# A change to a kernel

A Trainium2 kernel in Tile for eight cores. Each change is traced through the code before it is run; then its result is given, and at the end why.

## The kernel

This version passes the check below. Parts that the changes do not touch are left out, as marked.

~~~python
import numpy as np
import contextlib
import ml_dtypes
import concourse.bass as bass
from concourse import mybir
BF = mybir.dt.bfloat16
F32 = mybir.dt.float32
AF = mybir.ActivationFunctionType
ALU = mybir.AluOpType
AX = mybir.AxisListType
ALL8 = ("core_a", "core_b", "hbm")
G8 = [list(range(8))]
def input_shard_spec():
    return {
        "L0_ffn_Wg": (ALL8, None, None),
        "L0_ffn_Wu": (ALL8, None, None),
        "L0_ffn_Wd": (ALL8, None, None),
    }
def bc(ap, axis, n):
    sh = list(ap.shape)
    sh[axis] = n
    return ap.broadcast_to(sh)
def _consts():
# ... lines 24 to 26 left out
    cols, off = {}, 0
    parts = []
    def put(name, arr):
        nonlocal off
        m = np.zeros((128, arr.shape[1]), np.float32)
        m[: arr.shape[0]] = arr
        cols[name] = (off, arr.shape[1])
        off += arr.shape[1]
        parts.append(m)
    put("ident", np.eye(128))
    blkv = np.zeros((128, 2, 32))
    for hf in range(2):
# ... lines 39 to 48 left out
    for hf in range(2):
        rep[8 * hf + p // 16, hf, p] = 1
    put("rep", rep.reshape(32, 256))
    first = off
# ... lines 53 to 59 left out
    put("iota", np.tile(np.arange(32)[None, :], (128, 1)))
# ... lines 61 to 63 left out
BOUND_SQ = 225.0
def kernel(tc, ins, outs):
    nc = tc.nc
    V, S, T, P = nc.vector, nc.scalar, nc.tensor, nc.gpsimd
    ET = mybir.EngineType
    W = {k.replace("L0_xattn_", "").replace("L0_ffn_", ""): v for k, v in ins.items()}
    out = outs[0]
    blob, cols, nfirst = _consts()
    NB = blob.shape[1]
    cst_d = nc.inline_tensor(blob, name="cblob")
    wl_np = (np.arange(8)[None, :] < np.arange(8)[:, None]).astype(ml_dtypes.bfloat16)
    wl_d = nc.inline_tensor(wl_np, name="wltab")
    with contextlib.ExitStack() as es:
        cp = es.enter_context(tc.tile_pool(name="cp", bufs=1))
        wp = es.enter_context(tc.tile_pool(name="wp", bufs=2))
        ps_s = es.enter_context(tc.tile_pool(name="ps_s", bufs=2, space=bass.MemoryType.PSUM))
        ps_z = es.enter_context(tc.tile_pool(name="ps_z", bufs=1, space=bass.MemoryType.PSUM))
        ps_w = es.enter_context(tc.tile_pool(name="ps_w", bufs=2, space=bass.MemoryType.PSUM))
        ps_b = es.enter_context(tc.tile_pool(name="ps_b", bufs=1, space=bass.MemoryType.PSUM))
        es.enter_context(tc.manual_schedule(engines={ET.PE, ET.Activation, ET.DVE, ET.SP, ET.Pool}))
        def wps(shape, dt=F32):
            return ps_w.tile(shape, dt, tag="w", name="w")
        def bps_(shape, dt=F32):
            return ps_b.tile(shape, dt, tag="b", name="b")
        def sps(shape, dt=F32):
            return ps_s.tile(shape, dt, tag="s", name="s")
        def mm(out_, lhsT, rhs, start, stop):
            T.matmul(out_, lhsT, rhs, start=start, stop=stop, skip_group_check=True)
        ctx = ins["ctx_1024"]
        xj = ins["x"][:, :, :].rearrange("(i a r) t c -> r a t i c", r=8, a=2)
        xt = cp.tile([128, 2, 256], BF, name="xt")
        C = cp.tile([128, NB], BF, name="C")
        Wq_t = cp.tile([128, 2, 256], BF, name="Wq_t")
        Wcat = cp.tile([128, 4, 256], BF, name="Wcat")
        Wo_t = cp.tile([128, 2, 256], BF, name="Wo_t")
        braw = cp.tile([128, 8], BF, name="braw")
        nvr = cp.tile([1, 4, 16], BF, name="nvr")
        nvec = cp.tile([128, 4], BF, name="nvec")
        rows = cp.tile([1, 3, 256], BF, name="rows")
        yT = cp.tile([128, 4, 1536], BF, name="yT")
        yd = cp.tile([128, 128], BF, name="yd")
        wl = cp.tile([128, 8], BF, name="wl")
        Wr_t = cp.tile([128, 2, 33], BF, name="Wr_t")
        Wsg = cp.tile([128, 2, 704], BF, name="Wsg")
        Wsu = cp.tile([128, 2, 704], BF, name="Wsu")
        Wsd = cp.tile([88, 8, 256], BF, name="Wsd")
        Wg = cp.tile([128, 4, 2, 176], BF, name="Wg")
        Wu = cp.tile([128, 4, 2, 176], BF, name="Wu")
        Wd = cp.tile([88, 4, 2, 256], BF, name="Wd")
        def cc(name, rows_=128):
            o, n = cols[name]
            return C[0:rows_, o : o + n]
        vecs = ("qn_w", "qn_b", "kn_w", "kn_dca_w")
        for i in (0, 2):
            nc.scalar.dma_start(out=nvr[:, i, :], in_=W[vecs[i]][:].unsqueeze(0))
        for i in (3, 1):
            P.dma_start(out=nvr[:, i, :], in_=W[vecs[i]][:].unsqueeze(0))
        V.memset(xt[32:64], 0.0)
        V.memset(xt[96:128], 0.0)
        nc.scalar.dma_start(out=Wcat[:, 0, :], in_=W["Wk"][:, :])
        P.dma_start(out=Wcat[:, 1, :], in_=W["Wv"][:, :])
        pid_s = nc.sync.partition_id()
        pid_a = nc.scalar.partition_id()
        def load_y(j):
            src = ctx[bass.ds(pid_s + 8 * j, 1), :, :].rearrange("a t c -> (a t) c")
            nc.sync.dma_start_transpose(out=yT[:, j, 0:1408], in_=src[0:1408, :])
            nc.sync.dma_start_transpose(out=yT[:, j, 1408:1488], in_=src[1404:1484, :])
        load_y(0)
        for a in range(2):
            nc.scalar.dma_start(out=xt[64 * a : 64 * a + 56], in_=xj[bass.ds(pid_a, 1), a].rearrange("o t i c -> (o t) i c"))
        P.dma_start(out=C[:, 0:nfirst], in_=cst_d[:, 0:nfirst])
        P.dma_start(out=Wq_t[:], in_=W["Wq"][:, :].rearrange("(k p) n -> p k n", p=128))
        P.dma_start(out=rows[:, 0, :], in_=W["bq"][:].unsqueeze(0))
        for hf, nm in ((0, "bk"), (1, "bv")):
            b2 = W[nm][:].rearrange("(h two d) -> two h d", two=2, d=16)
            nc.sync.dma_start(out=braw[:, hf : hf + 1], in_=b2[0].unsqueeze(2))
        for i in range(4):
            P.dma_start(out=nvec[:, i : i + 1], in_=bc(W[vecs[i]][:].unsqueeze(0).unsqueeze(2), 0, 8))
        load_y(1)
        S.preload_act_table_set("natural_log_exp_and_others")
        V.memset(yT[:, :, 1488:1536], 0.0)
        eps6 = cp.tile([128, 1], F32, name="eps6")
        V.memset(eps6[:], 1e-6)
        eps5 = cp.tile([128, 1], F32, name="eps5")
        V.memset(eps5[:], 1e-5)
        onesr = cp.tile([1, 128], BF, name="onesr")
        V.memset(onesr[:], 1.0)
        onesf = cp.tile([1, 128], F32, name="onesf")
        V.memset(onesf[:], 1.0)
        V.memset(yd[:], 0.0)
        pid_v = nc.vector.partition_id()
        def late_loads_1():
            nc.sync.dma_start(out=Wcat[:, 2:4, :].rearrange("p a b -> p (a b)"), in_=W["Wkv_dca"][:, :])
            for j in range(4):
                nc.sync.dma_start(out=yd[32 * j : 32 * j + 16, :], in_=ctx[bass.ds(pid_s + 8 * j, 1), 1484:1500, :].rearrange("a t c -> (a t) c"))
            nc.sync.dma_start(out=rows[:, 2, :], in_=W["bkv_dca"][0:256].unsqueeze(0))
        def late_loads_2():
            load_y(2)
            nc.sync.dma_start(out=rows[:, 1, :], in_=W["bo"][:].unsqueeze(0))
            nc.sync.dma_start(out=Wo_t[:], in_=W["Wo"][:, :].rearrange("(k p) n -> p k n", p=128))
            for hf, nm in ((0, "bk"), (1, "bv")):
                b2 = W[nm][:].rearrange("(h two d) -> two h d", two=2, d=16)
                nc.sync.dma_start(out=braw[:, 4 + hf : 5 + hf], in_=b2[1].unsqueeze(2))
            bd = W["bkv_dca"][:].rearrange("(k p) -> p k", p=128)
            nc.sync.dma_start(out=braw[:, 6:8], in_=bd[:, 2:4])
        def late_loads_3():
            load_y(3)
            nc.sync.dma_start(out=C[:, nfirst:], in_=cst_d[:, nfirst:])
            nc.sync.dma_start(out=wl[:], in_=bc(wl_d[bass.ds(pid_s, 1), :], 0, 128))
            nc.sync.dma_start(out=Wr_t[:, :, 0:32], in_=W["Wr"][:, :].rearrange("(k p) n -> p k n", p=128))
            nc.sync.dma_start(out=Wr_t[:, :, 32:33], in_=W["Wse"][:, :].rearrange("(k p) n -> p k n", p=128))
        def late_loads_4():
            for e in range(4):
                nc.sync.dma_start(out=Wg[:, e], in_=W["Wg"][e].rearrange("(k p) n -> p k n", p=128))
                nc.sync.dma_start(out=Wu[:, e], in_=W["Wu"][e].rearrange("(k p) n -> p k n", p=128))
                nc.sync.dma_start(out=Wd[:, e], in_=W["Wd"][e].rearrange("(k p) n -> p k n", p=88))
            nc.sync.dma_start(out=Wsg[:], in_=W["Wsg"][:, :].rearrange("(k p) n -> p k n", p=128))
            nc.sync.dma_start(out=Wsu[:], in_=W["Wsu"][:, :].rearrange("(k p) n -> p k n", p=128))
            nc.sync.dma_start(out=Wsd[:], in_=W["Wsd"][:, :].rearrange("(k p) n -> p k n", p=88))
        nprod = cp.tile([1, 2, 2, 16], F32, name="nprod")
        nsq = cp.tile([1, 2, 2, 16], F32, name="nsq")
        nred = cp.tile([1, 6], F32, name="nred")
        flag_i = cp.tile([1, 1], mybir.dt.int32, name="flag_i")
        qab = cp.tile([128, 2, 2, 2], F32, name="qab")
        ffc = cp.tile([128, 1], F32, name="ffc")
        V.tensor_tensor(nprod[:], bc(nvr[:, 0:2, :].unsqueeze(2), 2, 2), bc(nvr[:, 2:4, :].unsqueeze(1), 1, 2), ALU.mult)
        V.tensor_tensor(nsq[:], nprod[:], nprod[:], ALU.mult)
        V.reduce_max(nred[:, 0:2], nsq[:, 0], axis=AX.X)
        V.reduce_sum(nred[:, 2:4], nsq[:, 1], axis=AX.X)
        V.reduce_max(nred[:, 4:5], nred[:, 0:4], axis=AX.X)
        V.tensor_scalar(flag_i[:], nred[:, 4:5], BOUND_SQ, None, op0=ALU.is_ge)
        V.tensor_scalar(nred[:, 5:6], nred[:, 4:5], BOUND_SQ, None, op0=ALU.is_lt)
        WKm = cp.tile([128, 16, 16], BF, name="WKm")
        WVm = cp.tile([128, 16, 16], BF, name="WVm")
        wc4 = Wcat[:, 0:2, :].rearrange("p a (h two d) -> p (a h) two d", two=2, d=16)
        wmean = cp.tile([128, 16], F32, name="wmean")
        for hf in range(2):
            h8 = slice(8 * hf, 8 * hf + 8)
            V.reduce_sum(wmean[:, h8], wc4[:, h8, 0, :], axis=AX.X)
            V.tensor_scalar(wmean[:, h8], wmean[:, h8], 1.0 / 16, None, op0=ALU.mult)
            V.tensor_tensor(WKm[:, h8], wc4[:, h8, 0, :], bc(wmean[:, h8].unsqueeze(2), 2, 16), ALU.subtract)
        P.tensor_copy(WVm[:], wc4[:, :, 1, :])
        csc = cp.tile([128, 3], F32, name="csc")
        o = cols["scol"][0]
        V.tensor_copy(csc[:], C[:, o : o + 3])
        ident = cc("ident")
        identf = cp.tile([128, 128], F32, name="identf")
        P.tensor_copy(identf[:], ident)
        Vball = cp.tile([128, 2, 12, 16, 32], BF, name="Vball")
        Vb = [Vball[:, i] for i in range(2)]
        bT = cp.tile([128, 2], F32, name="bT")
        qmask = cp.tile([128, 2, 4, 4], F32, name="qmask")
        st = cp.tile([128, 2, 6], F32, name="qst")
        mv = cp.tile([128, 2, 2], F32, name="qmv")
        rs = cp.tile([128, 2], F32, name="qrs")
        xln = cp.tile([128, 2, 256], BF, name="xln")
        xlT = cp.tile([128, 2, 2, 128], BF, name="xlT")
        def input_ln(i, norm=True):
            V.bn_stats(st[:, i], xt[:, i, :])
            V.bn_aggr(mv[:, i], st[:, i])
            S.activation(rs[:, i : i + 1], mv[:, i, 1:2], AF.Ln, bias=eps5[:])
            S.activation(rs[:, i : i + 1], rs[:, i : i + 1], AF.Exp, scale=-0.5)
            if norm:
                V.tensor_scalar(xln[:, i, :], xt[:, i, :], mv[:, i, 0:1], rs[:, i : i + 1], op0=ALU.subtract, op1=ALU.mult)
        def bias_cols():
            bps = wps([128, 2])
            mm(bps[:], cc("cent"), braw[:, 0:2], True, True)
            V.tensor_copy(bT[:], bps[:])
        qn = cp.tile([128, 2, 16, 16], F32, name="qn")
        QB = [cp.tile([128, 2, 4, 4, 56], BF if m == 0 else F32, name="QB%d" % m) for m in range(2)]
        hmq = cp.tile([128, 2, 2, 16], F32, name="hmq")
        tqs = cp.tile([128, 2, 2, 2, 64], F32, name="tqs")
        def coefs():
            fp = bps_([128, 1])
            mm(fp[:], onesf[0:1, :], nred[0:1, 5:6], True, True)
            V.tensor_copy(ffc[:], fp[:])
            V.scalar_tensor_tensor(qab[:, 1], bc(nvec[:, 0:2].unsqueeze(2), 2, 2), 0.25, bc(nvec[:, 2:4].unsqueeze(1), 1, 2), op0=ALU.mult, op1=ALU.mult)
            V.tensor_scalar(qab[:, 0], qab[:, 1], ffc[:, 0:1], None, op0=ALU.mult)
            m4 = bc(bc(cc("m4").unsqueeze(1).unsqueeze(1), 1, 2), 2, 4)
            V.tensor_tensor(qmask[:], bc(qab[:].rearrange("p g i m -> p g (i m)").unsqueeze(3), 3, 4), m4, ALU.mult)
        def xl_transpose(J, alloc):
            tp = alloc([128, 2, 128], BF)
            for k in range(2):
                T.transpose(tp[:, k, :], xln[:, J, 128 * k : 128 * k + 128], ident)
            V.tensor_copy(xlT[:, J], tp[:])
        def head_ln_1(dst, src, mm_, n):
            V.reduce_sum(mm_[:, 0], src, axis=AX.X)
            V.tensor_scalar(mm_[:, 0], mm_[:, 0], 1.0 / 16, None, op0=ALU.mult)
            V.tensor_tensor(dst, src, bc(mm_[:, 0].unsqueeze(2), 2, 16), ALU.subtract)
            sq = wp.tile([128, n, 16], F32, tag="hsq", name="hsq", bufs=1)
            S.activation(sq[:], dst, AF.Square)
            return sq
        def head_ln_2(dst, mm_, sq):
            vv = mm_[:, 1]
            V.reduce_sum(vv, sq[:], axis=AX.X)
            S.activation(vv, vv, AF.Ln, bias=eps6[:], scale=1.0 / 16)
            S.activation(vv, vv, AF.Exp, scale=-0.5)
            V.tensor_tensor(dst, dst, bc(vv.unsqueeze(2), 2, 16), ALU.mult)
        def build_q(m, j0, nj, h4, eng, plain=0):
            J = j0 // 2
            src = tqs[:, J, :, j0 % 2 : j0 % 2 + nj, 0:56]
            eng.tensor_scalar(QB[m][:, :, j0 : j0 + nj, h4, :], src, qmask[:, plain, m, h4 : h4 + 1], qmask[:, plain, 2 + m, h4 : h4 + 1], op0=ALU.mult, op1=ALU.add)
        def q_path(J, alloc):
            qps = alloc([128, 16, 16])
            q2 = qps[:].rearrange("p a b -> p (a b)")
            for k in range(2):
                mm(q2, xlT[:, J, k, :], Wq_t[:, k, :], k == 0, False)
            mm(q2, onesr[0:1, :], rows[:, 0, :], False, True)
            sq = head_ln_1(qn[:, J], qps[:], hmq[:, J], 16)
            yield
            head_ln_2(qn[:, J], hmq[:, J], sq)
            yield
            if J:
                yield
            tq = alloc([128, 2, 128])
            for k in range(2):
                T.transpose(tq[:, k, :], qn[:, J, 8 * k : 8 * k + 8, :].rearrange("p a b -> p (a b)"), identf[:])
            S.activation(tqs[:, J].rearrange("p k a t -> p k (a t)"), tq[:], AF.Copy)
            yield
        kst = {}
        def k_alloc(j):
            kst[j] = dict(
                kc=wp.tile([128, 2, 1536], BF, tag="kc", name="kc"),
                sq=wp.tile([128, 2, 1536], BF, tag="sq", name="sq", bufs=1),
            )
        def k_unit(j, c, hf, evac, sqeng, kp=None, nt=4):
            d = kst[j]
            cs = slice(512 * c, 512 * c + 512)
            if kp is None:
                kp = wps([128, 512])[:]
            w2 = WKm[:, 8 * hf : 8 * hf + 8, :].rearrange("p a b -> p (a b)")
            m = 128 // nt
            for q in range(nt):
                mm(kp[m * q : m * q + m], w2[:, m * q : m * q + m], yT[:, j, cs], True, True)
            kc, sq = d["kc"], d["sq"]
            if evac == "v":
                V.tensor_scalar(kc[:, hf, cs], kp, bT[:, hf : hf + 1], None, op0=ALU.add)
            else:
                S.activation(kc[:, hf, cs], kp, AF.Identity, bias=bT[:, hf : hf + 1])
            if sqeng == "p":
                P.tensor_tensor(sq[:, hf, cs], kc[:, hf, cs], kc[:, hf, cs], ALU.mult)
            elif sqeng == "v":
                V.tensor_tensor(sq[:, hf, cs], kc[:, hf, cs], kc[:, hf, cs], ALU.mult)
            else:
                S.activation(sq[:, hf, cs], kp, AF.Square, bias=bT[:, hf : hf + 1])
        def k_var(j, chunks, alloc=wps):
            d = kst[j]
            o_ = cols["blkv"][0]
            vp = alloc([128, 512])
            d["vp"] = vp
            for hf in range(2):
                for n_, c in enumerate(chunks):
                    mm(vp[32 * n_ : 32 * n_ + 32, :], C[:, o_ + 32 * hf : o_ + 32 * hf + 32], d["sq"][:, hf, 512 * c : 512 * c + 512], hf == 0, hf == 1)
        def k_rstd(j, chunks):
            d = kst[j]
            lnv = wp.tile([96, 512], F32, tag="lnv", name="lnv", bufs=1)
            rstd = wp.tile([96, 512], BF, tag="rstd", name="rstd")
            d["rstd"] = rstd
            r = 32 * len(chunks)
            S.activation(lnv[0:r], d["vp"][0:r], AF.Ln, bias=eps6[0:r, :])
            S.activation(rstd[0:r], lnv[0:r], AF.Exp, scale=-0.5)
        def k_rep(j, chunks):
            d = kst[j]
            d["rep"] = wp.tile([128, 2, 1536], BF, tag="rep", name="rep", bufs=1)
            for n_, c in enumerate(chunks):
                for hf in range(2):
                    src = d["rstd"][32 * n_ + 8 * hf : 32 * n_ + 8 * hf + 8, :]
                    nc.sync.dma_start(out=d["rep"][:, hf, 512 * c : 512 * c + 512], in_=bc(src.unsqueeze(1), 1, 16))
        def kn_alloc(j):
            kst[j]["kn"] = wp.tile([128, 2, 1536], BF, tag="kn", name="kn")
        def k_mul(j, c, hf, eng):
            d = kst[j]
            if "kn" not in d:
                kn_alloc(j)
            cs = slice(512 * c, 512 * c + 512)
            eng.tensor_tensor(d["kn"][:, hf, cs], d["kc"][:, hf, cs], d["rep"][:, hf, cs], ALU.mult)
        def v_unit(j, u, eng="v", nt=4):
            vb = Vb[j % 2]
            t = 2 * u
            vp = wps([128, 2, 256])
            for i in range(2):
                m = 128 // nt
                for q in range(nt):
                    mm(vp[m * q : m * q + m, i, :], yT[:, j, 128 * (t + i) + m * q : 128 * (t + i) + m * q + m], WVm[:].rearrange("p a b -> p (a b)"), True, True)
            vv = vp[:].rearrange("p u (h d) -> p u h d", d=16)
            if t < 10:
                if eng == "v":
                    V.tensor_copy(vb[:, t : t + 2, :, 0:16], vv)
                else:
                    S.activation(vb[:, t : t + 2, :, 0:16], vv, AF.Copy)
            else:
                V.tensor_copy(vb[:, t, :, 0:16], vv[:, 0])
                V.tensor_scalar(vb[:, t + 1, :, 0:16], vv[:, 1], csc[:, 1:2], None, op0=ALU.mult)
        def vinit(i, lo, hi):
            P.memset(Vb[i][:, lo:hi, :, 16:32], 1.0)
        def vinit_last(i):
            P.tensor_copy(Vb[i][:, 11, :, 16:32], bc(bc(csc[:, 1:2].unsqueeze(2), 1, 16), 2, 16))
        stile, ptile, ztile = {}, {}, {}
        def qk(j, t, shift=None):
            s = sps([128, 2, 512])
            stile[j, t] = s
            if shift:
                for rg in range(2):
                    mm(s[:, rg, 0:448], shift[0], shift[1 + rg], True, False)
            kn = kst[j]["kn"]
            for hf in range(2):
                for rg in range(2):
                    r = slice(64 * rg, 64 * rg + 64)
                    mm(s[:, rg, 224 * hf : 224 * hf + 224], kn[r, hf, 128 * t : 128 * t + 128], QB[0][r, hf, j].rearrange("p a b -> p (a b)"), not shift, True)
        def ex(j, t):
            p = wp.tile([128, 2, 448], BF, tag="p", name="p", bufs=4)
            ptile[j, t] = p
            S.activation(p[:], stile[j, t][:, :, 0:448], AF.Exp)
        def pv(j, t):
            vb, p = Vb[j % 2], ptile[j, t]
            if t == 0:
                ztile[j] = ps_z.tile([128, 4, 56], F32, tag="z", name="z")
            z = ztile[j]
            for i in range(4):
                rg, hf = i // 2, i % 2
                for g in range(4):
                    mm(z[32 * g : 32 * g + 32, i, :], vb[:, t, hf * 8 + rg * 4 + g, :], p[:, rg, 224 * hf + 56 * g : 224 * hf + 56 * g + 56], t == 0 and i == 0, t == 11)
        vd = cp.tile([128, 16, 32], F32, name="vd")
        kd = cp.tile([128, 16, 16], F32, name="kd")
        hmd = cp.tile([128, 2, 16], F32, name="hmd")
        ydT = cp.tile([128, 128], BF, name="ydT")
        kdT = cp.tile([128, 2, 128], F32, name="kdT")
        pd = cp.tile([128, 2, 448], F32, name="pd")
        def dca_prep():
            yp_ = bps_([128, 128], BF)
            T.transpose(yp_[:], yd[:], ident)
            V.tensor_copy(ydT[:], yp_[:])
            P.memset(vd[:, :, 16:32], 1.0)
            yield
            kv = bps_([128, 2, 256])
            mm(kv[:], ydT[:], Wcat[:, 2:4, :], True, False)
            mm(kv[:, 0, :], onesr[0:1, 0:128], rows[:, 2, :], False, True)
            V.tensor_copy(vd[:, :, 0:16], kv[:, 1, :].rearrange("p (h d) -> p h d", d=16))
            sq_ = head_ln_1(kd[:], kv[:, 0, :].rearrange("p (h d) -> p h d", d=16), hmd, 16)
# ... lines 403 to 405 left out
            yield
            kt = bps_([128, 2, 128])
            for k in range(2):
                T.transpose(kt[:, k, :], kd[:, 8 * k : 8 * k + 8, :].rearrange("p a b -> p (a b)"), identf[:])
            V.tensor_copy(kdT[:], kt[:])
            yield
        def dca_qk(rg):
            sd = bps_([128, 448])
            r = slice(64 * rg, 64 * rg + 64)
            for j in range(4):
                for hf in range(2):
                    mm(sd[32 * j : 32 * j + 32, 224 * hf : 224 * hf + 224], kdT[r, hf, 32 * j : 32 * j + 32], QB[1][r, hf, j].rearrange("p a b -> p (a b)"), True, True)
            return sd
        def dca_pv(z, j):
            r = slice(32 * j, 32 * j + 16)
            for i in range(4):
                rg, hf = i // 2, i % 2
                for g in range(4):
                    mm(z[32 * g : 32 * g + 32, i, :], vd[r, hf * 8 + rg * 4 + g, :], pd[r, rg, 224 * hf + 56 * g : 224 * hf + 56 * g + 56], True, True)
        zs = cp.tile([128, 2, 4, 128], F32, name="zs")
        cxd = cp.tile([128, 2, 256], F32, name="cxd")
        x1 = cp.tile([128, 2, 256], F32, name="x1")
        def startup():
            k_alloc(0)
            kp = [sps([128, 2, 512]) for _ in range(2)]
            bias_cols()
            k_unit(0, 0, 0, "a", "a", kp[0][:, 0, :], 1)
            input_ln(0)
            k_unit(0, 0, 1, "v", "v", kp[0][:, 1, :], 1)
            coefs()
            xl_transpose(0, bps_)
            q0 = q_path(0, bps_)
            next(q0)
            k_var(0, (0,))
            k_unit(0, 1, 0, "a", "p", kp[1][:, 0, :], 1)
            next(q0)
            k_rstd(0, (0,))
            k_unit(0, 1, 1, "a", "p", kp[1][:, 1, :], 1)
            kn_alloc(0)
            rp = sps([128, 2, 512])
            o_ = cols["rep"][0]
            for hf in range(2):
                mm(rp[:, hf, :], C[0:32, o_ + 128 * hf : o_ + 128 * hf + 128], kst[0]["rstd"][0:32, :], True, True)
            next(q0)
            for hf in range(2):
                V.tensor_tensor(kst[0]["kn"][:, hf, 0:512], kst[0]["kc"][:, hf, 0:512], rp[:, hf, :], ALU.mult)
            for h4 in range(4):
                build_q(0, 0, 1, h4, V)
            qk(0, 0)
            k_unit(0, 2, 0, "v", "p", None, 1)
            k_unit(0, 2, 1, "v", "v", None, 1)
            k_var(0, (1, 2))
            k_rstd(0, (1, 2))
            k_rep(0, (1, 2))
            late_loads_1()
            vinit(0, 0, 11)
            vinit_last(0)
            v_unit(0, 0)
            v_unit(0, 1)
            for h4 in range(4):
                build_q(0, 1, 1, h4, P)
            input_ln(1, False)
            P.memset(zs[:, :, :, 56:64], 1.0)
            P.memset(zs[:, :, :, 120:128], 1.0)
        startup()
        xBf = cp.tile([128, 2, 256], F32, name="xBf")
        wlo = cp.tile([128, 8, 128], BF, name="wlo")
        wlf = cp.tile([128, 8], F32, name="wlf")
        def chain(*gs):
            for g in gs:
                yield from g
        def q1_steps():
            V.tensor_scalar(xln[:, 1, :], xt[:, 1, :], mv[:, 1, 0:1], rs[:, 1:2], op0=ALU.subtract, op1=ALU.mult)
            yield
            xl_transpose(1, bps_)
            yield
            yield from q_path(1, bps_)
            for h4 in range(4):
                build_q(0, 2, 2, h4, P)
            for h4 in range(4):
                build_q(1, 0, 2, h4, P)
            for h4 in range(4):
                build_q(1, 2, 2, h4, P)
            yield
        def normalise(zsrc, dst, alloc):
            zt = alloc([128, 4, 4, 32])
            for i in range(4):
                T.transpose(zt[:, i].rearrange("p a b -> p (a b)"), zsrc[:, i, :], identf[:])
            rd = wp.tile([128, 4, 4], F32, tag="rd", name="rd")
            V.reciprocal(rd[:], zt[:, :, :, 16])
            V.tensor_tensor(
                dst.rearrange("p (hf rg g d) -> p rg hf g d", hf=2, rg=2, g=4),
                zt[:, :, :, 0:16].rearrange("p (rg hf) g d -> p rg hf g d", rg=2),
                bc(rd[:].rearrange("p (rg hf) g -> p rg hf g", rg=2).unsqueeze(4), 4, 16),
                ALU.mult,
            )
        def dca_rest():
            for rg in range(2):
                sd = dca_qk(rg)
                S.activation(pd[:, rg, :], sd[:], AF.Exp)
                yield
            for J in range(2):
                yield from dca_out(J)
        def dca_out(J):
            for a in range(2):
                zd = bps_([128, 4, 56])
                dca_pv(zd, 2 * J + a)
                V.tensor_copy(zs[:, 1, :, 64 * a : 64 * a + 56], zd[:])
                yield
            normalise(zs[:, 1], cxd[:, J, :], bps_)
            yield
        def bias_steps():
            bvf = cp.tile([128, 2], F32, name="bvf")
            V.tensor_tensor(bvf[:], braw[:, 4:6], braw[:, 6:8], ALU.add)
            bvs = cp.tile([128, 2, 2], BF, name="bvs")
# ... lines 521 to 530 left out
        def wlo_steps():
            V.tensor_copy(wlf[:], wl[:])
            for r in range(8):
                V.scalar_tensor_tensor(wlo[:, r, :], cc("same"), wlf[:, r : r + 1], cc("cross"), op0=ALU.mult, op1=ALU.add)
                if r % 2:
                    yield
        hb = cp.tile([128, 2, 288], BF, name="hb")
        hf32 = cp.tile([128, 256], F32, name="hf32")
        hl = cp.tile([128, 256], BF, name="hl")
        hTall = cp.tile([128, 2, 2, 128], BF, name="hTall")
        hlT = cp.tile([128, 2, 128], BF, name="hlT")
        sgate = cp.tile([128, 2], F32, name="sgate")
        wfull = cp.tile([128, 32], BF, name="wfull")
        ev = cp.tile([128, 8, 288], BF, name="ev")
        CT = cp.tile([128, 8, 128], BF, name="CT")
        base = cp.tile([128, 32], BF, name="base")
        xeT = cp.tile([128, 2, 128], BF, name="xeT")
        pw = cp.tile([32, 2, 128], BF, name="pw")
        flag2 = cp.tile([1, 1], mybir.dt.int32, name="flag2")
        flag3 = cp.tile([1, 1], mybir.dt.int32, name="flag3")
        act = cp.tile([88, 2, 8, 128], BF, name="act")
        am = cp.tile([88, 2, 128], BF, name="am")
        ye = cp.tile([128, 256], BF, name="ye")
        yall = cp.tile([128, 8, 256], BF, name="yall")
        fin = cp.tile([128, 2, 256], BF, name="fin")
        fall = cp.tile([128, 2, 8, 256], BF, name="fall")
        def take_z(j):
            a = j % 2
            V.tensor_copy(zs[:, 0, :, 64 * a : 64 * a + 56], ztile[j][:])
        def post(J, alloc):
            cf = wp.tile([128, 256], F32, tag="cf", name="cf", bufs=1)
            normalise(zs[:, 0], cf[:], alloc)
            V.tensor_tensor(cf[:], cf[:], cxd[:, J, :], ALU.add)
            cs_ = wp.tile([128, 2, 256], BF, tag="cs", name="cs", bufs=1)
# ... lines 565 to 571 left out
            cT = wp.tile([128, 4, 128], BF, tag="cT", name="cT", bufs=1)
# ... lines 573 to 578 left out
            st2 = wp.tile([128, 6], F32, tag="st2", name="st2")
            mv2 = wp.tile([128, 2], F32, tag="mv2", name="mv2")
# ... lines 581 to 583 left out
            r2 = wp.tile([128, 1], F32, tag="r2", name="r2")
# ... lines 585 to 595 left out
        def gate(lcol, J, scale):
            e1 = wp.tile([128, 1], F32, tag="e1", name="e1")
            V.tensor_scalar(e1[:], lcol, -80.0, None, op0=ALU.max)
            S.activation(e1[:], e1[:], AF.Exp, scale=-1.0)
            V.tensor_scalar(e1[:], e1[:], 1.0, 1.0 / scale, op0=ALU.add, op1=ALU.mult)
            V.reciprocal(sgate[:, J : J + 1], e1[:])
        def choose(J, alloc):
# ... lines 603 to 612 left out
            lg = wp.tile([128, 33], F32, tag="lg", name="lg")
            V.tensor_copy(lg[:], lp[:])
            m8 = wp.tile([128, 8], F32, tag="m8", name="m8")
# ... lines 616 to 622 left out
            nm = wp.tile([128, 2], F32, tag="nm", name="nm")
            V.tensor_scalar(nm[:, 0:1], m8[:, 0:1], -1.0, None, op0=ALU.mult)
            e_ = wp.tile([128, 32], F32, tag="e_", name="e_")
# ... lines 626 to 635 left out
        def route(J, alloc):
            mk = ev[:, :, 256:288]
            mo = wp.tile([128, 9, 4], BF, tag="mo", name="mo")
# ... lines 639 to 641 left out
            ng = wp.tile([128, 8, 4], F32, tag="ng", name="ng")
# ... lines 643 to 653 left out
            sel = wp.tile([128, 32, 32], BF, tag="sel", name="sel", bufs=1)
# ... lines 655 to 671 left out
            if J == 0:
                bt = wp.tile([128, 32], F32, tag="bt", name="bt")
# ... lines 674 to 677 left out
                mn = wp.tile([1, 1], F32, tag="mn", name="mn")
# ... lines 679 to 682 left out
        def glu(dst, gp, up, silu):
            n = gp.shape[-1]
            th = wp.tile([88, 512], F32, tag="th", name="th", bufs=2)
            if silu:
                S.activation(th[:, 0:n], gp, AF.Silu)
            else:
                S.activation(th[:, 0:n], gp, AF.Tanh, scale=0.5)
                V.scalar_tensor_tensor(th[:, 0:n], th[:, 0:n], 1.0, gp, op0=ALU.add, op1=ALU.mult)
            V.tensor_tensor(dst, th[:, 0:n], up, ALU.mult)
        def cmat(alloc):
            exm = cc("expand", 32)
            for q in range(2):
# ... lines 695 to 697 left out
                wbs = wp.tile([128, 4, 128], F32, tag="wbs", name="wbs", bufs=1)
# ... lines 699 to 724 left out
        def combine(J, alloc):
            cpz = alloc([128, 256])
            for k in range(8):
                T.matmul(cpz[:], CT[:, k, :], yall[:, k, :], start=(k == 0), stop=(k == 7))
            V.tensor_tensor(x1[:, J, :], cpz[:], x1[:, J, :], ALU.add)
            yield
        def shared_mm(J, f0, nf, gu):
            for i, w_ in enumerate((Wsg, Wsu)):
                for f in range(nf):
                    for k in range(2):
                        mm(gu[0:88, i, 128 * f : 128 * f + 128], w_[:, k, 88 * (f0 + f) : 88 * (f0 + f) + 88], hTall[:, J, k, :], k == 0 and f == 0 and (i == 0 or nf == 4), k == 1)
        def shared_glu(J, f0, nf, gu, silu):
            glu(act[:, J, f0 : f0 + nf, :].rearrange("p a b -> p (a b)"), gu[0:88, 0, 0 : 128 * nf], gu[0:88, 1, 0 : 128 * nf], silu)
        def shared_down(J, alloc):
            sp = alloc([128, 256])
            for f in range(8):
                T.matmul(sp[:], act[:, J, f, :], Wsd[:, f, :], start=(f == 0), stop=(f == 7))
            V.scalar_tensor_tensor(fin[:, J, :], sp[:], sgate[:, J : J + 1], x1[:, J, :], op0=ALU.mult, op1=ALU.add)
        oj = out[:, :, :].rearrange("(i a r) t c -> a i t r c", r=8, a=2)
        def put_out(J):
            with tc.collective(replica_groups=G8, shared_outs=[fall[:, J]], sems=1) as cl:
                (rsem,) = cl.sems
                cl.remote_dma_broadcast_einops(fall[:, J], fin[:, J, :], remote_sem=rsem, repeat="R p f -> S p R f")
                cl.wait_inc(rsem, 16, acquire=[fall[:, J]])
            for a in range(2):
                nc.sync.dma_start(out=oj[a, J], in_=fall[64 * a : 64 * a + 56, J])
        def shared_steps(J, alloc):
            for f0 in range(0, 8, 2):
                gu = alloc([88, 2, 256])
                shared_mm(J, f0, 2, gu)
                shared_glu(J, f0, 2, gu, False)
                yield
        def slow_attention():
            kst.clear()
            ones_b = cp.tile([128, 128], BF, name="ones_b")
# ... lines 760 to 768 left out
            m_ = cp.tile([128, 4, 4], F32, name="m_")
            dm = cp.tile([128, 2, 4, 112], BF, name="dm")
            def scr():
                return wp.tile([128, 448], F32, tag="p", name="mx", bufs=4)
            def col_max(src, nj):
                tm = bps_([112, 4, 128])
                for c in range(4):
                    T.transpose(tm[:, c, :], src[:, 112 * c : 112 * c + 112], identf[:])
                if nj == 1:
                    V.reduce_max(m_[0:112, :, 0], tm[:], axis=AX.X)
                else:
                    V.reduce_max(m_[0:112], tm[:].rearrange("p c (j k) -> p c j k", j=4)[:, :, :, 0:16], axis=AX.X)
            def diag_neg(rg, j):
                for c in range(4):
                    V.tensor_scalar(dm[0:112, rg, c, :], ident[0:112, 0:112], m_[0:112, c, j : j + 1], -1.0, op0=ALU.mult, op1=ALU.mult)
                return dm[0:112, rg].rearrange("p a b -> p (a b)")
            for rg in range(2):
# ... lines 786 to 792 left out
                V.tensor_tensor(mx[:], mx[:], sh[:], ALU.add)
                S.activation(pd[:, rg, :], mx[:], AF.Exp)
            for J in range(2):
                for _ in dca_out(J):
                    pass
            for j in range(4):
                k_alloc(j)
                for c in range(3):
                    for hf in range(2):
                        k_unit(j, c, hf, "v", "v", nt=1)
                k_var(j, (0, 1, 2))
                k_rstd(j, (0, 1, 2))
                k_rep(j, (0, 1, 2))
                for c in range(3):
                    for hf in range(2):
                        k_mul(j, c, hf, V)
                for u in range(6):
                    v_unit(j, u, nt=1)
                mx2 = [scr(), scr()]
                for t in range(12):
                    qk(j, t)
                    for rg in range(2):
                        if t == 0:
                            V.tensor_copy(mx2[rg][:], stile[j, t][:, rg, 0:448])
                        else:
                            V.tensor_tensor(mx2[rg][:], mx2[rg][:], stile[j, t][:, rg, 0:448], ALU.max)
                dms = []
# ... lines 820 to 829 left out
        def run(*gs):
            for g in gs:
                for _ in g:
                    pass
        sched = {}
        def at(i, f, *a):
            sched.setdefault(i, []).append((f, a))
        for u in range(4):
            at(1 + u // 2, k_mul, 0, 1 + u // 2, u % 2, V)
        for u, i in ((2, 0), (3, 3), (4, 6), (5, 8)):
            at(i, v_unit, 0, u)
        at(1, vinit, 1, 0, 11)
        at(1, vinit_last, 1)
        units = [(c, hf) for c in range(3) for hf in range(2)]
        for j in range(1, 4):
            b0 = 12 * (j - 1)
            at(0 if j == 1 else b0 - 6, k_alloc, j)
            for u, (c, hf) in enumerate(units):
                at(u if j == 1 else b0 - 6 + 2 * u, k_unit, j, c, hf, "vvavva"[u], "p" if j > 1 else "pvpvpv"[u])
                at(b0 + 9 + 2 * u, v_unit, j, u)
                at(b0 + 10 + c, k_mul, j, c, hf, P if (c, hf) in ((1, 1), (2, 1)) else V)
            b1_ = b0 + 6
            at(b1_, k_var, j, (0, 1, 2))
            at(b1_ + 1, k_rstd, j, (0, 1, 2))
            at(b1_ + 1, k_rep, j, (0, 1, 2))
        at(0, late_loads_2)
        at(4, late_loads_3)
        at(9, late_loads_4)
        at(32, lambda: S.preload_act_table_set("exp_and_others"))
        def idle(n):
            for _ in range(n):
                yield
        b1 = chain(q1_steps(), dca_prep(), bias_steps(), wlo_steps(), dca_rest())
        b2 = chain(post(0, bps_), choose(0, bps_), shared_steps(0, bps_), route(0, bps_), cmat(bps_), experts(0, bps_), idle(3), combine(0, bps_))
        tiles = [(j, t) for j in range(4) for t in range(12)]
        for i, (j, t) in enumerate(tiles):
            ex(j, t)
            if i + 1 < 48:
                qk(*tiles[i + 1])
            if t == 0 and j:
                pv(j - 1, 11)
                take_z(j - 1)
# ... lines 872 to 876 left out
            for f, a in sched.get(i, []):
                f(*a)
            if i >= 2 and next(b1, "end") == "end" and i >= 26:
                next(b2, None)
        pv(3, 11)
        for _ in b1:
            pass
        S.preload_act_table_set("natural_log_exp_and_others")
        take_z(3)
        c1 = post(1, wps)
        for _ in c1:
            next(b2, None)
        for _ in b2:
            pass
        shared_down(0, bps_)
        put_out(0)
        lps = wps([128, 1])
        for k in range(2):
            mm(lps[:], hTall[:, 1, k, :], Wr_t[:, k, 32:33], k == 0, k == 1)
        gate(lps[:], 1, 1.0)
        S.preload_act_table_set("silu_and_others")
        gus = []
        for q in range(2):
# ... lines 900 to 931 left out
~~~

## The check

Each version is built for the chip and then run in the instruction-level simulator with its race detector on. The run must end, and the outputs must be finite and agree with the reference within bounds. A version can fail by a data race, a semaphore race, a deadlock, NaN or inf, wrong values, a read of memory that it has not written, or a refusal by the build. The simulator fills memory that was never written with NaN and refuses most reads of bytes that still belong to an earlier tile. Tile gives a tile its slot at its first write; tiles of one tag take their slots in the order in which the code first writes them, while other ready work may be reordered; a deadlock over slots is found when the kernel is built.

## Change 1, to the kernel above

~~~diff
--- before.py
+++ after.py
@@ -113,35 +113,10 @@
         def cc(name, rows_=128):
             o, n = cols[name]
             return C[0:rows_, o : o + n]
-        vecs = ("qn_w", "qn_b", "kn_w", "kn_dca_w")
-        for i in (0, 2):
-            nc.scalar.dma_start(out=nvr[:, i, :], in_=W[vecs[i]][:].unsqueeze(0))
-        for i in (3, 1):
-            P.dma_start(out=nvr[:, i, :], in_=W[vecs[i]][:].unsqueeze(0))
+        warm = cp.tile([128, 512], BF, name="warm")
+        V.memset(warm[:], 0.0)
         V.memset(xt[32:64], 0.0)
         V.memset(xt[96:128], 0.0)
-        nc.scalar.dma_start(out=Wcat[:, 0, :], in_=W["Wk"][:, :])
-        P.dma_start(out=Wcat[:, 1, :], in_=W["Wv"][:, :])
-        pid_s = nc.sync.partition_id()
-        pid_a = nc.scalar.partition_id()
-        def load_y(j):
-            src = ctx[bass.ds(pid_s + 8 * j, 1), :, :].rearrange("a t c -> (a t) c")
-            nc.sync.dma_start_transpose(out=yT[:, j, 0:1408], in_=src[0:1408, :])
-            nc.sync.dma_start_transpose(out=yT[:, j, 1408:1488], in_=src[1404:1484, :])
-        load_y(0)
-        for a in range(2):
-            nc.scalar.dma_start(out=xt[64 * a : 64 * a + 56], in_=xj[bass.ds(pid_a, 1), a].rearrange("o t i c -> (o t) i c"))
-        P.dma_start(out=C[:, 0:nfirst], in_=cst_d[:, 0:nfirst])
-        P.dma_start(out=Wq_t[:], in_=W["Wq"][:, :].rearrange("(k p) n -> p k n", p=128))
-        P.dma_start(out=rows[:, 0, :], in_=W["bq"][:].unsqueeze(0))
-        for hf, nm in ((0, "bk"), (1, "bv")):
-            b2 = W[nm][:].rearrange("(h two d) -> two h d", two=2, d=16)
-            nc.sync.dma_start(out=braw[:, hf : hf + 1], in_=b2[0].unsqueeze(2))
-        for i in range(4):
-            P.dma_start(out=nvec[:, i : i + 1], in_=bc(W[vecs[i]][:].unsqueeze(0).unsqueeze(2), 0, 8))
-        load_y(1)
-        S.preload_act_table_set("natural_log_exp_and_others")
-        V.memset(yT[:, :, 1488:1536], 0.0)
         eps6 = cp.tile([128, 1], F32, name="eps6")
         V.memset(eps6[:], 1e-6)
         eps5 = cp.tile([128, 1], F32, name="eps5")
@@ -150,8 +125,39 @@
         V.memset(onesr[:], 1.0)
         onesf = cp.tile([1, 128], F32, name="onesf")
         V.memset(onesf[:], 1.0)
+        V.memset(yT[:, :, 1488:1536], 0.0)
         V.memset(yd[:], 0.0)
+        Vball = cp.tile([128, 2, 12, 16, 32], BF, name="Vball")
+        Vb = [Vball[:, i] for i in range(2)]
+        V.memset(Vb[0][:, 0:11, :, 16:32], 1.0)
+        pid_s = nc.sync.partition_id()
+        pid_a = nc.scalar.partition_id()
+        P.dma_start(out=Wcat[:, 0, :], in_=W["Wk"][:, :])
+        P.dma_start(out=Wcat[:, 1, :], in_=W["Wv"][:, :])
+        for a in range(2):
+            nc.scalar.dma_start(out=xt[64 * a : 64 * a + 56], in_=xj[bass.ds(pid_a, 1), a].rearrange("o t i c -> (o t) i c"))
+        def load_y(j):
+            src = ctx[bass.ds(pid_s + 8 * j, 1), :, :].rearrange("a t c -> (a t) c")
+            nc.sync.dma_start_transpose(out=yT[:, j, 0:1408], in_=src[0:1408, :])
+            nc.sync.dma_start_transpose(out=yT[:, j, 1408:1488], in_=src[1404:1484, :])
+        load_y(0)
+        for hf, nm in ((0, "bk"), (1, "bv")):
+            b2 = W[nm][:].rearrange("(h two d) -> two h d", two=2, d=16)
+            nc.scalar.dma_start(out=braw[:, hf : hf + 1], in_=b2[0].unsqueeze(2))
+        S.preload_act_table_set("natural_log_exp_and_others")
+        P.dma_start(out=C[:, 0:nfirst], in_=cst_d[:, 0:nfirst])
+        P.dma_start(out=Wq_t[:], in_=W["Wq"][:, :].rearrange("(k p) n -> p k n", p=128))
+        P.dma_start(out=rows[:, 0, :], in_=W["bq"][:].unsqueeze(0))
+        vecs = ("qn_w", "qn_b", "kn_w", "kn_dca_w")
+        for i in range(4):
+            P.dma_start(out=nvr[:, i, :], in_=W[vecs[i]][:].unsqueeze(0))
+        for i in range(4):
+            nc.sync.dma_start(out=nvec[:, i : i + 1], in_=bc(W[vecs[i]][:].unsqueeze(0).unsqueeze(2), 0, 8))
+        load_y(1)
         pid_v = nc.vector.partition_id()
+        wps_ = ps_w.tile([128, 512], F32, tag="w", name="w")
+        for _ in range(10):
+            mm(wps_[:], warm[:, 0:128], warm[:], True, True)
         def late_loads_1():
             nc.sync.dma_start(out=Wcat[:, 2:4, :].rearrange("p a b -> p (a b)"), in_=W["Wkv_dca"][:, :])
             for j in range(4):
@@ -186,31 +192,18 @@
         flag_i = cp.tile([1, 1], mybir.dt.int32, name="flag_i")
         qab = cp.tile([128, 2, 2, 2], F32, name="qab")
         ffc = cp.tile([128, 1], F32, name="ffc")
-        V.tensor_tensor(nprod[:], bc(nvr[:, 0:2, :].unsqueeze(2), 2, 2), bc(nvr[:, 2:4, :].unsqueeze(1), 1, 2), ALU.mult)
-        V.tensor_tensor(nsq[:], nprod[:], nprod[:], ALU.mult)
-        V.reduce_max(nred[:, 0:2], nsq[:, 0], axis=AX.X)
-        V.reduce_sum(nred[:, 2:4], nsq[:, 1], axis=AX.X)
-        V.reduce_max(nred[:, 4:5], nred[:, 0:4], axis=AX.X)
-        V.tensor_scalar(flag_i[:], nred[:, 4:5], BOUND_SQ, None, op0=ALU.is_ge)
-        V.tensor_scalar(nred[:, 5:6], nred[:, 4:5], BOUND_SQ, None, op0=ALU.is_lt)
         WKm = cp.tile([128, 16, 16], BF, name="WKm")
         WVm = cp.tile([128, 16, 16], BF, name="WVm")
         wc4 = Wcat[:, 0:2, :].rearrange("p a (h two d) -> p (a h) two d", two=2, d=16)
         wmean = cp.tile([128, 16], F32, name="wmean")
-        for hf in range(2):
+        def wk_prep(hf):
             h8 = slice(8 * hf, 8 * hf + 8)
             V.reduce_sum(wmean[:, h8], wc4[:, h8, 0, :], axis=AX.X)
             V.tensor_scalar(wmean[:, h8], wmean[:, h8], 1.0 / 16, None, op0=ALU.mult)
             V.tensor_tensor(WKm[:, h8], wc4[:, h8, 0, :], bc(wmean[:, h8].unsqueeze(2), 2, 16), ALU.subtract)
-        P.tensor_copy(WVm[:], wc4[:, :, 1, :])
         csc = cp.tile([128, 3], F32, name="csc")
-        o = cols["scol"][0]
-        V.tensor_copy(csc[:], C[:, o : o + 3])
         ident = cc("ident")
         identf = cp.tile([128, 128], F32, name="identf")
-        P.tensor_copy(identf[:], ident)
-        Vball = cp.tile([128, 2, 12, 16, 32], BF, name="Vball")
-        Vb = [Vball[:, i] for i in range(2)]
         bT = cp.tile([128, 2], F32, name="bT")
         qmask = cp.tile([128, 2, 4, 4], F32, name="qmask")
         st = cp.tile([128, 2, 6], F32, name="qst")
@@ -234,6 +227,13 @@
         hmq = cp.tile([128, 2, 2, 16], F32, name="hmq")
         tqs = cp.tile([128, 2, 2, 2, 64], F32, name="tqs")
         def coefs():
+            V.tensor_tensor(nprod[:], bc(nvr[:, 0:2, :].unsqueeze(2), 2, 2), bc(nvr[:, 2:4, :].unsqueeze(1), 1, 2), ALU.mult)
+            V.tensor_tensor(nsq[:], nprod[:], nprod[:], ALU.mult)
+            V.reduce_max(nred[:, 0:2], nsq[:, 0], axis=AX.X)
+            V.reduce_sum(nred[:, 2:4], nsq[:, 1], axis=AX.X)
+            V.reduce_max(nred[:, 4:5], nred[:, 0:4], axis=AX.X)
+            V.tensor_scalar(flag_i[:], nred[:, 4:5], BOUND_SQ, None, op0=ALU.is_ge)
+            V.tensor_scalar(nred[:, 5:6], nred[:, 4:5], BOUND_SQ, None, op0=ALU.is_lt)
             fp = bps_([128, 1])
             mm(fp[:], onesf[0:1, :], nred[0:1, 5:6], True, True)
             V.tensor_copy(ffc[:], fp[:])
@@ -263,7 +263,7 @@
             J = j0 // 2
             src = tqs[:, J, :, j0 % 2 : j0 % 2 + nj, 0:56]
             eng.tensor_scalar(QB[m][:, :, j0 : j0 + nj, h4, :], src, qmask[:, plain, m, h4 : h4 + 1], qmask[:, plain, 2 + m, h4 : h4 + 1], op0=ALU.mult, op1=ALU.add)
-        def q_path(J, alloc):
+        def q_path(J, alloc, first=False):
             qps = alloc([128, 16, 16])
             q2 = qps[:].rearrange("p a b -> p (a b)")
             for k in range(2):
@@ -278,6 +278,13 @@
             tq = alloc([128, 2, 128])
             for k in range(2):
                 T.transpose(tq[:, k, :], qn[:, J, 8 * k : 8 * k + 8, :].rearrange("p a b -> p (a b)"), identf[:])
+            if J == 0 and first:
+                for h4 in range(4):
+                    src, w_, b_ = tq[:, :, 0:56], qmask[:, 0, 0, h4 : h4 + 1], qmask[:, 0, 2, h4 : h4 + 1]
+                    if h4 % 2:
+                        S.activation(QB[0][:, :, 0, h4, :], src, AF.Identity, bias=b_, scale=w_)
+                    else:
+                        V.tensor_scalar(QB[0][:, :, 0, h4, :], src, w_, b_, op0=ALU.mult, op1=ALU.add)
             S.activation(tqs[:, J].rearrange("p k a t -> p k (a t)"), tq[:], AF.Copy)
             yield
         kst = {}
@@ -287,14 +294,18 @@
                 sq=wp.tile([128, 2, 1536], BF, tag="sq", name="sq", bufs=1),
             )
         def k_unit(j, c, hf, evac, sqeng, kp=None, nt=4):
-            d = kst[j]
-            cs = slice(512 * c, 512 * c + 512)
             if kp is None:
                 kp = wps([128, 512])[:]
+            k_mm(j, c, hf, kp, nt)
+            k_post(j, c, hf, evac, sqeng, kp)
+        def k_mm(j, c, hf, kp, nt=1):
             w2 = WKm[:, 8 * hf : 8 * hf + 8, :].rearrange("p a b -> p (a b)")
             m = 128 // nt
             for q in range(nt):
-                mm(kp[m * q : m * q + m], w2[:, m * q : m * q + m], yT[:, j, cs], True, True)
+                mm(kp[m * q : m * q + m], w2[:, m * q : m * q + m], yT[:, j, 512 * c : 512 * c + 512], True, True)
+        def k_post(j, c, hf, evac, sqeng, kp):
+            d = kst[j]
+            cs = slice(512 * c, 512 * c + 512)
             kc, sq = d["kc"], d["sq"]
             if evac == "v":
                 V.tensor_scalar(kc[:, hf, cs], kp, bT[:, hf : hf + 1], None, op0=ALU.add)
@@ -428,43 +439,46 @@
         def startup():
             k_alloc(0)
             kp = [sps([128, 2, 512]) for _ in range(2)]
+            wk_prep(0)
+            V.bn_stats(st[:, 0], xt[:, 0, :])
+            V.bn_aggr(mv[:, 0], st[:, 0])
+            wk_prep(1)
+            P.tensor_copy(identf[:], ident)
+            S.activation(rs[:, 0:1], mv[:, 0, 1:2], AF.Ln, bias=eps5[:])
+            S.activation(rs[:, 0:1], rs[:, 0:1], AF.Exp, scale=-0.5)
+            V.tensor_scalar(xln[:, 0, :], xt[:, 0, :], mv[:, 0, 0:1], rs[:, 0:1], op0=ALU.subtract, op1=ALU.mult)
+            k_mm(0, 0, 0, kp[0][:, 0, :])
+            k_mm(0, 0, 1, kp[0][:, 1, :])
             bias_cols()
-            k_unit(0, 0, 0, "a", "a", kp[0][:, 0, :], 1)
-            input_ln(0)
-            k_unit(0, 0, 1, "v", "v", kp[0][:, 1, :], 1)
-            coefs()
             xl_transpose(0, bps_)
-            q0 = q_path(0, bps_)
+            k_post(0, 0, 0, "a", "a", kp[0][:, 0, :])
+            q0 = q_path(0, bps_, True)
+            k_post(0, 0, 1, "v", "v", kp[0][:, 1, :])
             next(q0)
             k_var(0, (0,))
-            k_unit(0, 1, 0, "a", "p", kp[1][:, 0, :], 1)
+            k_mm(0, 1, 0, kp[1][:, 0, :])
+            k_mm(0, 1, 1, kp[1][:, 1, :])
             next(q0)
             k_rstd(0, (0,))
-            k_unit(0, 1, 1, "a", "p", kp[1][:, 1, :], 1)
+            coefs()
             kn_alloc(0)
             rp = sps([128, 2, 512])
             o_ = cols["rep"][0]
             for hf in range(2):
                 mm(rp[:, hf, :], C[0:32, o_ + 128 * hf : o_ + 128 * hf + 128], kst[0]["rstd"][0:32, :], True, True)
-            next(q0)
+            k_post(0, 1, 0, "a", "p", kp[1][:, 0, :])
             for hf in range(2):
                 V.tensor_tensor(kst[0]["kn"][:, hf, 0:512], kst[0]["kc"][:, hf, 0:512], rp[:, hf, :], ALU.mult)
-            for h4 in range(4):
-                build_q(0, 0, 1, h4, V)
+            next(q0)
+            k_post(0, 1, 1, "v", "p", kp[1][:, 1, :])
             qk(0, 0)
-            k_unit(0, 2, 0, "v", "p", None, 1)
+            k_unit(0, 2, 0, "a", "p", None, 1)
             k_unit(0, 2, 1, "v", "v", None, 1)
-            k_var(0, (1, 2))
-            k_rstd(0, (1, 2))
-            k_rep(0, (1, 2))
-            late_loads_1()
-            vinit(0, 0, 11)
-            vinit_last(0)
-            v_unit(0, 0)
-            v_unit(0, 1)
+            P.tensor_copy(WVm[:], wc4[:, :, 1, :])
+            V.tensor_copy(csc[:], C[:, cols["scol"][0] : cols["scol"][0] + 3])
             for h4 in range(4):
                 build_q(0, 1, 1, h4, P)
-            input_ln(1, False)
+            vinit_last(0)
             P.memset(zs[:, :, :, 56:64], 1.0)
             P.memset(zs[:, :, :, 120:128], 1.0)
         startup()
@@ -834,12 +848,19 @@
         sched = {}
         def at(i, f, *a):
             sched.setdefault(i, []).append((f, a))
+        at(0, v_unit, 0, 0)
+        at(0, input_ln, 1, False)
+        at(0, k_var, 0, (1, 2))
+        at(0, k_rstd, 0, (1, 2))
+        at(0, k_rep, 0, (1, 2))
+        at(1, late_loads_1)
+        at(1, v_unit, 0, 1)
         for u in range(4):
-            at(1 + u // 2, k_mul, 0, 1 + u // 2, u % 2, V)
-        for u, i in ((2, 0), (3, 3), (4, 6), (5, 8)):
+            at(2 + 2 * (u // 2), k_mul, 0, 1 + u // 2, u % 2, V)
+        for u, i in ((2, 2), (3, 5), (4, 7), (5, 9)):
             at(i, v_unit, 0, u)
-        at(1, vinit, 1, 0, 11)
-        at(1, vinit_last, 1)
+        at(2, vinit, 1, 0, 11)
+        at(2, vinit_last, 1)
         units = [(c, hf) for c in range(3) for hf in range(2)]
         for j in range(1, 4):
             b0 = 12 * (j - 1)
@@ -852,8 +873,8 @@
             at(b1_, k_var, j, (0, 1, 2))
             at(b1_ + 1, k_rstd, j, (0, 1, 2))
             at(b1_ + 1, k_rep, j, (0, 1, 2))
-        at(0, late_loads_2)
-        at(4, late_loads_3)
+        at(2, late_loads_2)
+        at(5, late_loads_3)
         at(9, late_loads_4)
         at(32, lambda: S.preload_act_table_set("exp_and_others"))
         def idle(n):
~~~

### Trace

1. Hunks in order.
 - Preamble: new `warm` ([128,512] BF, 1 KiB per partition). The loads of `Wcat`, `xt`, `braw`, `nvr` and `nvec` move between queues. `Vball` is declared earlier, and DVE writes `Vb[0][:, 0:11, :, 16:32]`. Ten matmuls go into one tag `w` PSUM tile.
 - Setup: the `nvr` products move into `coefs`, `WKm` becomes `wk_prep(hf)`, and the `WVm`, `csc` and `identf` copies move.
 - `q_path`: `first` writes `QB[0][:, :, 0, h4, :]` straight from `tq`.
 - `k_unit` is split into `k_mm` and `k_post`.
 - `startup` is reordered.
 - The schedule gains entries at 0 and 1; `k_mul`, `v_unit`, `vinit` and `late_loads_2/3` move.

2. Preamble writes. `V.memset(xt[32:64], 0.0)` still precedes the `xt` DMAs that cover 32:56 of it, so the DMA wins and rows 56:64 stay zero. `yT[:, :, 1488:1536]` is disjoint from the transposed ranges 0:1408 and 1408:1488, so moving that memset changes no value. `yd` is zeroed before `late_loads_1`. `pid_s` and `pid_a` are read before their first use in `load_y(0)` and the `xt` load.

3. Are the moved DMAs legal on their new queues? `braw` goes from sync to scalar and `nvec` from Pool to sync. The Trainium skill's DMA page ties casts and accumulation to the Pool queue. Columns 0 and 2 of `vecs` were loaded on scalar into the BF `nvr` before, so those need no cast; 1 and 3 are sibling norm vectors that were only seen on Pool, and a different dtype for them would be odd but is not printed. The [8,16,1] to [128,1] form already ran on sync for `braw`. All DMA transposes stay on the sync queue, so no second transpose stream appears.

4. Warm matmuls. `mm(wps_[:], warm[:, 0:128], warm[:], True, True)` reads only bytes that `V.memset(warm[:], 0.0)` wrote, and its output is 512 fp32, one bank. Nobody reads it. Tag `w` has two slots: warm takes slot 0, the `bias_cols` tile slot 1, the `k_var` tile slot 0 after the tenth matmul. The first later group there uses start=True. PSUM totals 4 + 1 + 2 + 1 = 8 banks, unchanged.

5. `startup` on tag `s` (two slots). First writes: `kp[0]` at `k_mm(0, 0, 0, ...)`, `kp[1]` at `k_mm(0, 1, 0, ...)`, then `rp`, then the tile of `qk(0, 0)`. Can `rp` wait for something issued after it? `kp[0]` is last read by `k_post(0, 0, 0, ...)` on ACT and `k_post(0, 0, 1, ...)` on DVE, both earlier in the code. placeholder All of these stand before `qk(0, 0)`. The next tile, `qk(0,1)`, takes the other of these two slots. No wait points forward.

6. `startup` on tag `b` (one slot): `tp`, `qps`, `fp`, `tq`. `tp` ends with the `xlT` copy, `qps` with the subtract in `head_ln_1`, and `fp` with `V.tensor_copy(ffc[:], fp[:])`. Each last reader precedes the next first write. On tag `w`, `vp` for chunk 0 is read by `k_rstd(0, (0,))` before `k_unit(0, 2, 1, ...)` needs its slot. Consequently the in-order engines have no cycle.

7. Who writes each moved operand first? `wk_prep(0)` and `wk_prep(1)` precede both `k_mm` calls. `identf` is copied by Pool before `next(q0)` reaches its transposes. `bT` is written in `bias_cols()` before either `k_post`. `xln[:, 0]` is normalised before `xl_transpose(0, bps_)`. `nred` is computed at the head of `coefs`, ahead of its matmul. `csc` precedes `vinit_last(0)`. `flag_i` is also written in `coefs`, long before any branch after the loop can read it.

8. New `QB` path. The third `next(q0)` runs after `coefs()`, so `qmask` is written. `tq[:, :, 0:56]` is [128,2,56], and `tqs[:, 0, :, 0, 0:56]` holds the same columns, since a=0 spans 0:64. `qmask[:, 0, 0, h4]` and `qmask[:, 0, 2, h4]` equal the `build_q` operands for m=0. ACT with pointer scale and bias gives scale*in+bias, the form the skill's ScalarE page states. DVE (h4 0, 2) and ACT (1, 3) share one PSUM bank: could they collide? Tile serialises same-bank accesses of two engines within a tensor. The Copy into `tqs` remains, so j=1 and `QB[1]` still have a source.

9. `k_var(0, (0,))` needs `sq` chunk 0: half 0 from ACT Square, half 1 from DVE, both issued before. `rp` reads `rstd[0:32]`, exactly the rows written for one chunk. The split `k_unit` passes `nt` to `k_mm`, so the later nt=4 and the slow path nt=1 calls behave as before.

10. Loop at i=0: `v_unit(0,0)`, `input_ln(1, False)`, `k_var`, `k_rstd`, `k_rep`, then `k_alloc(1)` and `k_unit(1, 0, 0)`. `sq` has one buffer; is its old reader before its new writer? The `at(0, k_var, 0, (1, 2))` entry was appended before the j=1 loop, so yes. `input_ln(1)` also precedes `q1_steps`, which starts at i=2.

11. `k_mul` for chunk 1 runs at i=2 and `qk(0,4)` is issued at i=3; chunk 2 runs at i=4 and `qk(0,8)` at i=7. `rep`, with one buffer, is rewritten at i=7 by `k_rep(1)`, after those readers. Hence the delay is covered.

12. `v_unit`: the lines 872 to 876 holding the ordinary `pv` are left out; `pv(j - 1, 11)` at t == 0 shows a lag of one. Under that lag pv(0,0) is at 1 (unit 0 at 0), pv(0,2) at 3 (unit 1 at 1), pv(0,4) at 5 (unit 2 at 2), pv(0,6) at 7 (unit 3 at 5), pv(0,8) at 9 (unit 4 at 7), pv(0,10) at 11 (unit 5 at 9). The ones columns of slots 0:11 come from the DVE memset, slot 11 from `vinit_last(0)`. The ones columns of `Vb[1]` are filled at i=2, well before `pv(1,0)`, at i=13 under that lag.

13. Late loads: `late_loads_1` at 1 precedes `dca_prep`, reached after seven `q1_steps` yields (i=2 to 8). `late_loads_2` at 2 precedes `k_unit(2, ...)` at 6 and `bias_steps`. `late_loads_3` at 5 precedes j=3 work at 18 and, as far as printed, the later users of the second part of `C`; the bodies of `bias_steps` and part of `dca_prep` are unseen.

14. Weighing: no missing writer, forward slot wait or illegal operand was found. The riskiest new access is the alternating DVE and ACT read of `tq` with `qmask`; `coefs()` standing before the third `next(q0)` and Tile's same-bank ordering close it. The hidden `pv` lag is the remaining doubt. The forecast is that the version passes.

Verdict before the run: it passes the check (chance of passing: 89 in 100).

### Result

The version passed the check.

## Why change 1 passed

A near version read memory that it had not written, or went out of bounds:

~~~text
concourse.bass_interp.WorkerFailure: Worker process crashed during simulation: 1 (exit code 1), 2 (exit code 1), 3 (exit code 1), 4 (exit code 1), 5 (exit code 1), 6 (exit code 1), 7 (exit code 1), 8 (exit code 1)
Worker 1 raised RuntimeError: Attempt to read data for sbuf tensor kn_284 (id: 68) accessed memory that's uninitialized
(The other workers' errors are in this exception's `raised`, and on stderr.)
~~~

From that version to this one:

~~~diff
--- before.py
+++ after.py
@@ -849,13 +849,13 @@
         def at(i, f, *a):
             sched.setdefault(i, []).append((f, a))
-        at(0, k_var, 0, (1, 2))
         at(0, v_unit, 0, 0)
         at(0, input_ln, 1, False)
-        at(1, k_rstd, 0, (1, 2))
-        at(1, k_rep, 0, (1, 2))
+        at(0, k_var, 0, (1, 2))
+        at(0, k_rstd, 0, (1, 2))
+        at(0, k_rep, 0, (1, 2))
         at(1, late_loads_1)
         at(1, v_unit, 0, 1)
         for u in range(4):
-            at(3 + u // 2, k_mul, 0, 1 + u // 2, u % 2, V)
+            at(2 + 2 * (u // 2), k_mul, 0, 1 + u // 2, u % 2, V)
         for u, i in ((2, 2), (3, 5), (4, 7), (5, 9)):
             at(i, v_unit, 0, u)
~~~

The place that the near version broke is the handover of `kn` chunk 1 of j=0 from DVE to the score matmuls. In every trip the loop runs `ex`, then (except in the last) `qk(*tiles[i + 1])`, and only later the entries of `sched.get(i, [])`. So work scheduled at trip i comes after the `qk` of tile i + 1 in the code.

`qk(0, 4)` is the first to read chunk 1 (`kn` columns 512 on) and is issued in trip 3; `qk(0, 8)` opens chunk 2 in trip 7. The passing line `at(2 + 2 * (u // 2), k_mul, 0, 1 + u // 2, u % 2, V)` writes chunk 1 in trip 2 and chunk 2 in trip 4, both ahead.

The near version had `at(3 + u // 2, ...)`: chunk 1 in trip 3, after that trip's `qk`. A read traced before its write has nothing to wait for, so the matmul met bytes never written, as the message says of `kn_284`. The message does not name the reading instruction; in the printed code only `qk` reads `kn`, and `qk(0, 4)` is the first of its calls to meet chunk 1 unwritten. Moving `k_rstd` and `k_rep` from trip 1 to trip 0 is not the repair: in trip 1 they would still stand ahead of the product in trip 2, and the move only lengthens that lead. The rule comes from the code order and the message.

The trace in hindsight. The forecast was right. Step 11 decided it: it set `k_mul` of chunk 1 at i=2 against `qk(0,4)` at i=3, and chunk 2 at i=4 against i=7. It did not say that `qk` stands before the scheduled entries within a trip, which is why equality at 3 would fail, but its numbers hold. One statement in step 1 is false, without effect on the verdict: it lists `xt` among the loads that move between queues, but `xt` is loaded by `nc.scalar.dma_start` before and after, and only its place in the order changes. Step 12 took the `pv` lag of one from `pv(j - 1, 11)`, with the ordinary `pv` lines left out; step 13 left the bodies of `bias_steps` and `dca_prep` open; step 3 left open the dtype of vectors 1 and 3. The pass settles these for the simulator; nothing was run on a chip.

To carry over. When a producer is moved to a later trip of a software-pipelined loop, compare its position inside the trip with that of the look-ahead reader: here work scheduled at trip i that `qk` reads must serve tile i + 2 or later.
